# A change to a kernel

A Trainium2 kernel in raw Bass for eight cores. Each change is traced through the code before it is run; then its result is given, and at the end why.

## The inputs

From the reference program:

~~~python
kernel_name = 'mk_seq_preln_d1_jaxref_1024_4bc10d'
def setup_inputs(seed: int = 0):
    np.random.seed(seed)
    _w = jnp.asarray
    def _L0_attn_setup():
        import jax, jax.numpy as jnp
        import numpy as np
        B, T, C = (2, 2048, 1024)
        H, HS = (16, 64)
        key = jax.random.key(seed)
        k1, k2, k3, k4 = jax.random.split(key, 4)
        x = jax.random.normal(k1, (B, T, C), dtype=jnp.float32)
        w_qkv = jax.random.normal(k2, (H, 3 * HS, C), dtype=jnp.float32) * C ** (-0.5)
        w_proj = jax.random.normal(k3, (C, C), dtype=jnp.float32) * C ** (-0.5)
        b_proj = jax.random.normal(k4, (C,), dtype=jnp.float32) * 0.01
        return {'x': x, 'w_qkv': w_qkv, 'w_proj': w_proj, 'b_proj': b_proj}
    _L0_attn_in = _L0_attn_setup()
    def _L0_ffn_setup():
        import jax, jax.numpy as jnp
        import numpy as np
        D_IN, D_HID = (1024, 4096)
        def _ternary(key, shape):
            return jax.random.randint(key, shape, -1, 2).astype(jnp.float32)
        def _tlin(x, w, s):
            return jnp.einsum('bsi,oi->bso', x, w) * s
        key = jax.random.key(seed)
        ks = jax.random.split(key, 12)
        inv = lambda fan: 1.0 / np.sqrt(fan).astype(np.float32)
        return {'x': jax.random.normal(ks[0], (4, 2048, D_IN), dtype=jnp.float32), 'w1_w': _ternary(ks[1], (D_HID, D_IN)), 'w1_s': jax.random.uniform(ks[2], (D_HID,), dtype=jnp.float32) * inv(D_IN), 'w2_w': _ternary(ks[3], (D_HID, D_IN)), 'w2_s': jax.random.uniform(ks[4], (D_HID,), dtype=jnp.float32) * inv(D_IN), 'h1_w': _ternary(ks[5], (D_HID, D_HID)), 'h1_s': jax.random.uniform(ks[6], (D_HID,), dtype=jnp.float32) * inv(D_HID), 'h2_w': _ternary(ks[7], (D_HID, D_HID)), 'h2_s': jax.random.uniform(ks[8], (D_HID,), dtype=jnp.float32) * inv(D_HID), 'w3_w': _ternary(ks[9], (D_IN, D_HID)), 'w3_s': jax.random.uniform(ks[10], (D_IN,), dtype=jnp.float32) * inv(D_HID)}
    _L0_ffn_in = _L0_ffn_setup()
    _d = {
        "L0_attn_x": _L0_attn_in["x"],
        "L0_attn_w_qkv": _L0_attn_in["w_qkv"],
        "L0_attn_w_proj": _L0_attn_in["w_proj"],
        "L0_attn_b_proj": _L0_attn_in["b_proj"],
        "L0_ffn_w1_w": _L0_ffn_in["w1_w"],
        "L0_ffn_w1_s": _L0_ffn_in["w1_s"],
        "L0_ffn_w2_w": _L0_ffn_in["w2_w"],
        "L0_ffn_w2_s": _L0_ffn_in["w2_s"],
        "L0_ffn_h1_w": _L0_ffn_in["h1_w"],
        "L0_ffn_h1_s": _L0_ffn_in["h1_s"],
        "L0_ffn_h2_w": _L0_ffn_in["h2_w"],
        "L0_ffn_h2_s": _L0_ffn_in["h2_s"],
        "L0_ffn_w3_w": _L0_ffn_in["w3_w"],
        "L0_ffn_w3_s": _L0_ffn_in["w3_s"],
    }
    _x0 = _d["L0_attn_x"]
    _d["L0_attn_x"] = jax.random.normal(jax.random.fold_in(jax.random.key(seed), 1), (16, 2048, 1024), dtype=_x0.dtype)
    del _x0
    return _d
~~~

## The kernel

This version passes the check below. Parts that the changes do not touch are left out, as marked.

~~~python
from contextlib import ExitStack
import numpy as np
import concourse.bass as bass
import concourse.mybir as mybir
from concourse.bass_utils import run_bass_kernel_spmd
F32 = mybir.dt.float32
BF16 = mybir.dt.bfloat16
AF = mybir.ActivationFunctionType
ALU = mybir.AluOpType
AX = mybir.AxisListType
# ... lines 11 to 17 stand in the diff
        self.events, self.late, self.norms, self.fill = [], [], [], []
        for i in range(4):
            self.add("ld", 0, i)
        for item in self.prepare(0, NQT):
            self.add(*item)
        second = self.pass_of(1)
        for qc in range(NQC):
            side = []
            if qc + 1 < NQC:
                side += self.prepare(qc + 1, NQT)
            if qc == NQC - 1:
                for c in range(1, NQC):
                    side += self.qk(1, c) + second[c]
                for c in range(NQC):
                    side += self.qk(2, c)
                for tp in range(NQT // 4):
                    side += self.v(1, tp)
            elif qc == NQC - 2:
                side += self.qk(1, 0) + second[0]
            self.weave(0, self.main(qc), [side])
        for g in range(1, G):
            side, lns = [], []
# ... lines 40 to 45 stand in the diff
            if g // 2 + 1 < G // 2:
                half = NQT // 4
                for tp in range(half * (g % 2), half * (g % 2) + half):
                    self.fill.insert(3 * (tp % half) + 2, ("v", g // 2 + 1, tp))
            if g < NHP - 1 and B > 1:
                each = -(-NQT // (NHP - 3))
                tiles = range((g - 1) * each, min(g * each, NQT))
                lns = [("ld", 1, i) for i in tiles]
# ... lines 54 to 64 stand in the diff
            self.value(self.late.pop(0))
        for item in self.norms:
            self.add(*item)
        self.number, self.slot, self.before = {}, {}, {}
        last = {}
        holder, ended = [None, None, None], [0, 0]
        for at, e in enumerate(self.events):
# ... lines 72 to 78 stand in the diff
                ended[k] = len(self.events) if kind == "pj" else at
            elif kind == "res":
                ended[self.slot["pj", e[1], 0]] = at
            elif kind in ("q", "k", "v") and e[3] == 0:
                self.before[e] = holder[2]
                holder[2] = e
        self.total = last
    def add(self, *event):
        kind = event[0]
        self.events.append(event)
        if kind in ("q", "k", "v") and event[3] == 1:
# ... lines 90 to 95 stand in the diff
        return [(qc, h, kt) for h in range(2) for kt in range(4 * qc + 4)]
    def qk(self, g, tt):
        return [(kind, g, tt, c) for kind in ("q", "k") for c in range(2)]
    def v(self, vg, tp):
        return [("v", vg, tp, c) for c in range(2)]
    def first_pass(self, g, qc):
        out = [("s1", g, qt, kc) for qt in range(4 * qc, 4 * qc + 4) for kc in range(qc + 1)]
        return out + [("nm", g, qc)]
    def pass_of(self, g):
# ... lines 105 to 111 stand in the diff
        for i in range(4 * qc, 4 * qc + 4):
            if i + 4 < NQT:
# ... lines 114 to 122 stand in the diff
        done = [0] * len(streams)
        spare = max(0, len(self.fill) - 2 * self.NQC)
        pieces = []
        given = 0
        for n, (qc, h, kt) in enumerate(items):
            self.add("s2", g, qc, h, kt)
            self.late.append((g, qc, h, kt))
            for k, stream in enumerate(streams):
# ... lines 131 to 144 left out
            if len(self.late) > 3:
                last = self.value(self.late.pop(0))
# ... lines 147 to 160 left out
        g, qc, h, kt = item
# ... lines 162 to 169 left out
def build(cfg):
    B, T, C, H, DH, SW = (cfg[k] for k in ("B", "T", "C", "H", "DH", "SW"))
    NCC, NQT, NQC, NHP, TOK, ND = C // 128, T // 128, T // 512, H // 2, B * T, DH // 128
# ... lines 173 to 179 stand in the diff
    def inp(name, shape):
        return dt(name, shape, F32, kind="ExternalInput").ap()
    x_in = inp("x", [TOK, C])
    wqk_in = inp("wqkT", [NHP, 128, NCC * 256])
    wv_in = inp("wvT", [NHP // 2, 128, NCC * 256])
    wproj_in = inp("wprojT", [128, NCC * C])
    bproj_bc = inp("bproj_bc", [128, C])
# ... lines 187 to 192 left out
    ident_in = inp("ident", [128, 128])
    mask_in = inp("mask", [128, 128])
    out_hbm = dt("out", [TOK, C], F32, kind="ExternalOutput").ap()
    x1_hbm = dt("x1_scratch", [TOK, C], F32, kind="Internal").ap()
    oT_hbm = dt("oT_scratch", [NHP, 128, TOK], BF16, kind="Internal").ap()
    xn2_hbm = dt("xn2_scratch", [TOK, C], BF16, kind="Internal").ap()
# ... lines 199 to 206 left out
    def sb(name, n, dtype=BF16):
        a = nc.alloc_sbuf_tensor_at(name, [128, n], dtype, offset=at[0]).ap()
        at[0] = (at[0] + n * (2 if dtype == BF16 else 4) + 31) // 32 * 32
        return a
    ident, mask = sb("ident_s", 128), sb("mask_s", 128)
# ... lines 212 to 215 left out
    w3sv = sb("w3sv", NCC, F32)
    stats = [sb(f"stats{k}", 12, F32) for k in range(2)]
    mv = [sb(f"mv{k}", 2, F32) for k in range(4)]
# ... lines 219 to 225 stand in the diff
    QB = [sb("QB0", T)]
    wqk = [sb(f"wqk{k}", NCC * 256) for k in range(2)]
    wv = [sb(f"wv{k}", NCC * 256) for k in range(2)]
    QB += [sb(f"QB{k}", T) for k in range(1, 3)]
    KA, KB = ([sb(f"{n}{k}", T) for k in range(3)] for n in ("KA", "KB"))
    Vb = [sb(f"V{k}", NQT * 2 * 192) for k in range(2)]
    Pt = [sb(f"Pt{k}", 512) for k in range(8)]
    nmz = [sb(f"nmz{k}", 512) for k in range(2)]
# ... lines 234 to 238 left out
    xa = [sb(f"xa{k}", C, F32) for k in range(4)]
    xn = [sb(f"xn{k}", C) for k in range(2)]
    endA = at[0]
# ... lines 242 to 255 stand in the diff
    yT = [sb(f"yT{k}", SW, F32) for k in range(2)]
# ... lines 257 to 272 stand in the diff
    sps = [spair[:, :512], spair[:, 512:]]
    ops, fillb = opair[:, :512], opair[:, 512:]
    def sem(name):
        return st.enter_context(nc.semaphore(name))
    s_const, s_constf, s_half = sem("const_cast"), sem("const_loaded"), sem("half_set")
    s_zero, s_one = sem("zeros_set"), sem("ones_set")
    s_wqk = [sem(f"wqk_loaded{k}") for k in range(2)]
    s_wv = [sem(f"wv_loaded{k}") for k in range(2)]
    s_cw = {n: sem(f"{n}_cast") for n in ("w12", "h1", "h2", "w3")}
    s_xa = [sem(f"xa_loaded{k}") for k in range(4)]
# ... lines 283 to 288 stand in the diff
    s_nt, s_nr = sem("max_rows"), sem("max_rows_copied")
    s_s2, s_ex, s_av, s_o = sem("scores2"), sem("exp_done"), sem("value_step"), sem("value_done")
    s_n0 = sem("o_copied")
# ... lines 292 to 302 stand in the diff
    s_y, s_ye, s_yt = sem("w3_group"), sem("y_done"), sem("y_transposed")
    s_x2l = [sem(f"x2_loaded{k}") for k in range(2)]
    s_x2, s_out = sem("x2_ready"), sem("out_stored")
    def psum_free(t, event):
        before = plan.before[event]
        if before is None:
            return
        kind = before[0]
        if kind == "s1":
# ... lines 312 to 317 stand in the diff
            t.wait_ge(s_qe, 2 * num["qe", before[1], before[2]])
        elif kind == "k":
            t.wait_ge(s_ke, 2 * num["ke", before[1], before[2]])
        else:
            t.wait_ge(s_ve2, num["ve", before[1], before[2]])
# ... lines 323 to 336 stand in the diff
        p.wait_ge(s_half, 1)
        casts = []
        for n in range(0, ND, 4):
            casts.append(("w12", w12B[n:n + 4].rearrange("a p n -> (a p) n"),
                          w12_in[n:n + 4].rearrange("a p n -> (a p) n")))
        for name, to, of, count in (("h1", h1B, h1_in, ND), ("h2", h2B, h2_in, ND), ("w3", w3B, w3_in, NCC)):
# ... lines 343 to 349 stand in the diff
            if e[0] == "s2" and e[1] > started:
                g = started = e[1]
                if g == G - NHP:
                    p.wait_ge(s_k, num["ke", g - 1, NQC - 1])
                    p.wait_ge(s_v, num["ve", g // 2 - 1, NQT // 2 - 1])
                    p.dma_start(out=wprojS, in_=wproj_in, max_dma_last_dim=8192).then_inc(s_wp, 16)
            elif e[0] == "qe" and e[2] == 0 and 1 <= e[1] < G - 1:
                to = e[1] + 1
                p.wait_ge(s_k, num["ke", to - 2, NQC - 1])
                p.dma_start(out=wqk[to % 2], in_=wqk_in[to % NHP]).then_inc(s_wqk[to % 2], 16)
            elif e[0] == "ve" and e[2] == 0 and 1 <= e[1] < G // 2 - 1:
                to = e[1] + 1
                p.wait_ge(s_v, num["ve", to - 2, NQT // 2 - 1])
                p.dma_start(out=wv[to % 2], in_=wv_in[to % (NHP // 2)]).then_inc(s_wv[to % 2], 16)
            elif e[0] == "zero":
                set_zero(p, e[1])
            if e[0] == "s2" and e[1] > 0 and e[3:] in ((0, 0), (1, 0)) and e[2] >= NQC - 2:
                part = 2 * (e[2] - NQC + 2) + e[3] + 1
                upto = (4 * (e[1] - 1) + part) * early // (4 * (G - 1))
                if upto > given:
                    p.wait_ge(s_ex, num[e] - 4)
                for name, to, of in casts[given:upto]:
                    p.dma_start(out=to, in_=of, max_dma_last_dim=8192).then_inc(s_cw[name], 16)
                given = upto
            elif e[0] == "ln":
                ln_scale(p, e[1] * NQT + e[2])
# ... lines 376 to 382 stand in the diff
            elif e[0] == "pb":
                add_bias(p, e[1])
            elif e[0] == "pa":
                normalise_row(p, e[1])
        for oc in range(ND):
# ... lines 388 to 417 stand in the diff
        p.tensor_scalar(out=vare[n % 2], in0=mv[n % 4][:, 1:2], scalar1=1e-5, scalar2=None,
                        op0=ALU.add).then_inc(s_ve, 1)
        p.wait_ge(s_ve, n + 1)
        if n >= 2:
            p.wait_ge(s_ap, n - 1)
        p.tensor_tensor(out=rstd[n % 2], in0=vare[n % 2], in1=half, op=ALU.pow).then_inc(s_rs, 1)
    def ln_apply(eng, n, src, dst):
        eng.tensor_scalar(out=dst, in0=src, scalar1=mv[n % 4][:, 0:1], scalar2=rstd[n % 2],
                          op0=ALU.subtract, op1=ALU.mult).then_inc(s_ap, 1)
    def scale_out(p, event):
        g, qc = event[1:]
        u = g * NQC + qc
# ... lines 430 to 434 left out
    def sync_program(e):
        started = False
        for ev in plan.events:
            if ev[0] == "ld":
                n = ev[1] * NQT + ev[2]
                if n >= 4:
                    e.wait_ge(s_ap, n - 3)
                e.dma_start(out=xa[n % 4], in_=x_in[n * 128:(n + 1) * 128, :]).then_inc(s_xa[n % 4], 16)
            elif ev[0] == "ln" and not started:
                started = True
# ... lines 445 to 451 stand in the diff
                e.dma_start(out=xnT[b % 2].rearrange("p (cc x) -> p cc x", x=T)[:, :, i * 128:(i + 1) * 128],
                            in_=xn[n % 2], transpose=True).then_inc(s_xt[n % 2], 16)
            elif ev[0] == "n3":
                g, qc = ev[1:3]
                u = g * NQC + qc
                e.wait_ge(s_n3, num[ev])
                e.dma_start(out=oT_hbm[g % NHP][:, g // NHP * T + qc * 512: g // NHP * T + qc * 512 + 512],
                            in_=oT[u % 4]).then_inc(s_ot[u % 4], 16)
            elif ev[0] == "pl":
                q = ev[1]
                if q == 0:
                    e.wait_ge(s_ap, B * NQT)
                    for k in range(4):
                        e.wait_ge(s_ot[k], 16 * ((G - NHP) * NQC // 4))
                load_tile(e, q)
            elif ev[0] == "pa":
                q = ev[1]
                store_x1(e, q)
                e.wait_ge(s_ap, B * NQT + q + 1)
# ... lines 471 to 478 stand in the diff
        for s in range(NSW):
            for n in range(W12N):
                if s == 0 and n == 0:
                    e.wait_ge(s_cw["w12"], 16 * (ND // 4))
                if s == 0 and n == 2:
                    e.wait_ge(s_av, plan.total["av"])
                if n >= 3:
                    e.wait_ge(s_gb, (s * ND + 2 * (n - 2)) * TH)
                elif s > 0:
                    e.wait_ge(s_y, (s * NCC - 2 + n) * TH)
# ... lines 489 to 492 left out
                    for f in range(s * NCC - 3, s * NCC):
                        store_out(e, f)
# ... lines 495 to 513 stand in the diff
                for oc in range(ND):
                    u = layer * ND + oc
                    if u >= 3:
                        e.wait_ge(s_g, (s * 2 * ND + u - 2) * TH)
                    else:
                        e.wait_ge(s_gb, (s * ND + 2 * (W12N - 2 + u)) * TH)
# ... lines 520 to 523 left out
            if s == 0:
                e.wait_ge(s_cw["w3"], 16 * (NCC // 2))
            for oc in range(NCC):
                if oc >= 3:
                    e.wait_ge(s_y, (s * NCC + oc - 2) * TH)
                else:
                    e.wait_ge(s_g, (s * 2 * ND + 2 * ND - 2 + oc) * TH)
# ... lines 531 to 535 left out
                    store_out(e, s * NCC + oc - 3)
        for f in range(NSW * NCC - 3, NSW * NCC):
# ... lines 538 to 571 stand in the diff
            e.dma_start(out=x2v[:, :, k * C // 2:(k + 1) * C // 2],
                        in_=view[:, :, k * C // 2:(k + 1) * C // 2]).then_inc(s_x2l[k], 16)
    def store_out(e, f):
        s, oc = f // NCC, f % NCC
        e.wait_ge(s_x2, f + 1)
        view = out_hbm[s * SW:(s + 1) * SW, :].rearrange("(i p) c -> p i c", p=128)
        e.dma_start(out=view[:, :, oc * 128:(oc + 1) * 128],
                    in_=x2.rearrange("p (i c) -> p i c", c=C)[:, :, oc * 128:(oc + 1) * 128]).then_inc(s_out, 16)
    def proj_qk(t, kind, g, tt, c):
        b = g // NHP
        if c == 0:
            t.wait_ge(s_wqk[g % 2], 16 * (g // 2 + 1))
            ln_ready(t, b, 4 * tt + 3)
            psum_free(t, (kind, g, tt, 0))
        part = 0 if kind == "q" else 1
        for cc in range(c * (NCC // 2), (c + 1) * (NCC // 2)):
            m = t.matmul(fillb, wqk[g % 2][:, cc * 256 + part * 128: cc * 256 + part * 128 + 128],
                         xnT[b % 2][:, cc * T + tt * 512: cc * T + tt * 512 + 512],
                         start=(cc == 0), stop=(cc == NCC - 1))
        if c == 1:
            m.then_inc(s_q if kind == "q" else s_k, 1)
    def proj_v(t, vg, tp, c):
        b = vg * 2 // NHP
        tok = 2 * tp + c
        if c == 0:
            t.wait_ge(s_wv[vg % 2], 16 * (vg // 2 + 1))
            ln_ready(t, b, tok + 1)
            psum_free(t, ("v", vg, tp, 0))
        for cc in range(NCC):
            m = t.matmul(fillb[:, c * 256: c * 256 + 256],
                         xnT[b % 2][:, cc * T + tok * 128: cc * T + tok * 128 + 128],
# ... lines 603 to 608 stand in the diff
        diag = kc == qt // 4
        w = (qt % 4 + 1) * 128 if diag else 512
        t.wait_ge(s_qe, 2 * num["qe", g, qt // 4])
        t.wait_ge(s_ke, 2 * num["ke", g, qt // 4])
        psum_free(t, event)
        pair = ((QB[k3][64:128], KB[k3][64:128]), (QA[k3][0:64], KA[k3][0:64]))
        for i, (q, k) in enumerate(pair):
            m = t.matmul(slot(event)[:, i * 512: i * 512 + w], q[:, qt * 128:(qt + 1) * 128],
                         k[:, kc * 512: kc * 512 + w], start=True, stop=not diag)
        if diag:
            for i in range(2):
                m = t.matmul(slot(event)[:, i * 512 + w - 128: i * 512 + w], ident, mask,
# ... lines 621 to 623 left out
        g, qc = event[1:]
# ... lines 625 to 631 left out
    def scores2(t, event):
        g, qc, h, kt = event[1:]
# ... lines 634 to 643 left out
        if diag:
            m = t.matmul(sps[n % 2][:, :128], mask, ident, start=False, stop=True)
        m.then_inc(s_s2, 1)
    def values(t, event):
        g, qc, h, kt = event[1:]
        n = num["s2", g, qc, h, kt]
        last = kt == 4 * qc + 3
        off = max(0, kt - 4 * qc) * 128
        if kt == 0:
            if g * NQC + qc > 0:
                before = (g, qc - 1) if qc > 0 else (g - 1, NQC - 1)
                emptied = num["n0", g, qc, 0] if h == 1 else num[("n0",) + before + (1,)]
                t.wait_ge(s_n0, emptied)
                t.wait_ge(s_n1, emptied)
            elif h == 1:
                t.wait_ge(s_n0, 1)
                t.wait_ge(s_n1, 1)
            if g % 2 == 0 and qc == 0 and h == 0:
                t.wait_ge(s_one, 5)
            t.wait_ge(s_ve2, num["ve", g // 2, 2 * qc + 1])
        t.wait_ge(s_ex, n)
        v = Vb[g // 2 % 2][:, (kt * 2 + g % 2) * 192 + 64 * h:(kt * 2 + g % 2) * 192 + 64 * h + 128]
        m = t.matmul(ops[:, off:512], v, Pt[n % 8][:, :512 - off], start=(kt == 0), stop=last)
        m.then_inc(s_av, 1)
# ... lines 668 to 674 stand in the diff
            m.then_inc(s_pj, 1)
    def finish_group(t, f):
        to = spair if f % 2 == 0 else opair
        t.wait_ge(s_ye, (f + 1) * TH)
        if f >= 2:
            t.wait_ge(s_x2, f - 1)
        for i in range(NTC):
            m = t.transpose(to[:, i * 128:(i + 1) * 128], yT[f % 2][:, i * 128:(i + 1) * 128], identf)
# ... lines 683 to 685 left out
    def tensor_program(t):
        t.wait_ge(s_const, 32)
        for e in plan.events:
            if e[0] in ("q", "k"):
# ... lines 690 to 695 stand in the diff
                max_rows(t, e)
            elif e[0] == "s2":
# ... lines 698 to 700 left out
            elif e[0] == "pj":
                q, c = e[1:]
# ... lines 703 to 715 stand in the diff
                t.wait_ge(s_wf[nw % 3], 16 * (nw // 3 + 1))
                for o in range(2):
                    oc = 2 * n + o
# ... lines 719 to 725 stand in the diff
                                    t.wait_ge(s_si, (u - 1) * TH + th + 1)
                                else:
                                    t.wait_ge(s_hm, (u - 1) * TH + th + 1)
                            if oc == 0 and s > 0:
                                t.wait_ge(s_ye, s * NCC * TH)
                            for cc in range(NCC):
                                w = o * 2 * NCC * 128 + part * NCC * 128 + cc * 128
                                m = t.matmul(fb(2 * part + th), wf[nw % 3][:, w:w + 128],
                                             xln2[:, cc * SW + th * 512: cc * SW + th * 512 + 512],
                                             start=(cc == 0), stop=(cc == NCC - 1))
# ... lines 736 to 743 stand in the diff
                            for c in range(4):
                                proj_piece(t, spair, q, c)
# ... lines 746 to 748 left out
            for layer in range(2):
                src = hT if layer == 0 else gT
                for oc in range(ND):
                    u = (s * 2 + layer) * ND + oc
                    t.wait_ge(s_wf[nw % 3], 16 * (nw // 3 + 1))
                    if oc == 0:
                        if layer == 0:
                            t.wait_ge(s_hm, (s + 1) * ND * TH)
                        else:
                            t.wait_ge(s_ge, u * TH)
                    for th in range(TH):
                        if oc >= 2:
                            t.wait_ge(s_ge, (u - 2) * TH + th + 1)
# ... lines 762 to 765 left out
                        m.then_inc(s_g, 1)
                    nw += 1
            t.wait_ge(s_ge, (s + 1) * 2 * ND * TH)
            for oc in range(NCC):
                u = s * NCC + oc
                t.wait_ge(s_wf[nw % 3], 16 * (nw // 3 + 1))
                for th in range(TH):
                    if oc >= 2:
                        t.wait_ge(s_ye, (u - 2) * TH + th + 1)
# ... lines 775 to 783 left out
    def ln_stats(v, n, src):
# ... lines 785 to 788 left out
        if n >= 4:
            v.wait_ge(s_ap, n - 3)
        v.bn_aggr(mv[n % 4], stats[n % 2][:, :6 * NST]).then_inc(s_mv, 1)
    def part_max(v, event):
        g, qt, kc = event[1:]
        qc, j = qt // 4, qt % 4
        w = (j + 1) * 128 if kc == qc else 512
        pm = pmax[(g * NQC + qc) % 2]
        v.wait_ge(s_s1, num[event])
# ... lines 798 to 800 left out
    def row_max(v, event):
        g, qc = event[1:]
# ... lines 803 to 805 left out
        v.wait_ge(s_mx, num["s1", g, 4 * qc + 3, qc])
# ... lines 807 to 811 left out
        step, g, qc, h = event
# ... lines 813 to 826 left out
    def set_ones(v, k):
        v.wait_ge(s_zero, k + 1)
        v.memset(KA[k][64:65], 1.0)
        v.memset(KB[k][0:1], 1.0).then_inc(s_one, 1)
    def vector_program(v):
        for k in range(2):
            v.memset(Vb[k].rearrange("p (a x) -> p a x", x=192)[:, :, 64:128], 1.0).then_inc(s_one, 1)
        for e in plan.events:
            if e[0] == "ln":
                n = e[1] * NQT + e[2]
                v.wait_ge(s_xa[n % 4], 16 * (n // 4 + 1))
                ln_stats(v, n, xa[n % 4])
            elif e[0] == "la" and e[1] == 0:
# ... lines 840 to 846 stand in the diff
            elif e[0] == "s1":
                part_max(v, e)
# ... lines 849 to 852 left out
            elif e[0] == "res":
                residual(v, e[1], slot(("pj", e[1], 0)))
        for s in range(NSW):
            for oc in range(ND):
                for th in range(TH):
                    n = (s * ND + oc) * TH + th
                    if n == 0 or n == (ND - 4) * TH:
                        v.wait_ge(s_n3, G * NQC)
                        for k in range(4):
                            v.wait_ge(s_ot[k], 16 * (G * NQC // 4))
# ... lines 863 to 868 left out
                if s == 0:
                    for q in tiles_after(oc):
# ... lines 871 to 876 left out
    def final_add(v, f):
        s, oc = f // NCC, f % NCC
        v.wait_ge(s_yt, f + 1)
        v.wait_ge(s_x2l[oc // (NCC // 2)], 16 * (s + 1))
        cols = x2.rearrange("p (i c) -> p i c", c=C)[:, :, oc * 128:(oc + 1) * 128]
        v.tensor_tensor(out=cols, in0=(spair if f % 2 == 0 else opair).rearrange("p (i c) -> p i c", c=128)[:, :NTC],
                        in1=cols, op=ALU.add).then_inc(s_x2, 1)
# ... lines 884 to 891 stand in the diff
        ln_stats(v, B * NQT + q, x1(q))
    def scalar_program(a):
        for e in plan.events:
            if e[0] == "qe":
                g, tt = e[1:]
                a.wait_ge(s_q, num[e])
                if g >= 3:
                    a.wait_ge(s_s2, num["s2", g - 3, NQC - 1, 1, NQT - 1])
# ... lines 900 to 903 left out
            elif e[0] == "ke":
                g, tt = e[1:]
                a.wait_ge(s_k, num[e])
                if g < 3:
# ... lines 908 to 913 stand in the diff
                dst = Vb[vg % 2].rearrange("p (a h d) -> p a h d", h=3, d=64)[:, 4 * tp:4 * tp + 4, 0:3:2, :]
                a.wait_ge(s_v, num[e])
                if vg >= 2:
                    a.wait_ge(s_av, num["av", 2 * vg - 3, NQC - 1, 1, NQT - 1])
                a.copy(dst, src).then_inc(s_ve2, 1)
            elif e[0] == "nr":
                g, qc = e[1:]
                src = slot(("nt", g, qc))
                a.wait_ge(s_nt, num[e])
                a.copy(QB[g % 3][0:1, qc * 512:(qc + 1) * 512], src[0:1, 0:512]).then_inc(s_nr, 1)
                a.copy(QA[g % 3][64:65, qc * 512:(qc + 1) * 512], src[64:65, 0:512]).then_inc(s_nr, 1)
            elif e[0] == "n0":
# ... lines 926 to 931 left out
                a.copy(oc_[u % 2][o], ops[o]).then_inc(s_n0, 1)
# ... lines 933 to 941 left out
        a.wait_ge(s_av, plan.total["av"])
        for s in range(NSW):
            for oc in range(ND):
                for th in range(TH):
                    n = (s * ND + oc) * TH + th
                    a.wait_ge(s_ga, n + 1)
                    if n >= TH:
                        a.wait_ge(s_hm, n - TH + 1)
                    a.activation(out=silu[:, th * 512:(th + 1) * 512], in_=fb(th), func=AF.Silu,
                                 scale=w1sv[:, oc:oc + 1]).then_inc(s_si, 1)
            for layer in range(2):
                dst, scale = (gT, h1sv) if layer == 0 else (hT, h2sv)
                for oc in range(ND):
                    for th in range(TH):
                        n = ((s * 2 + layer) * ND + oc) * TH + th
                        a.wait_ge(s_g, n + 1)
# ... lines 958 to 965 stand in the diff
                                     in_=fb((oc % 2) * 2 + th), func=AF.Gelu,
                                     scale=scale[:, oc:oc + 1]).then_inc(s_ge, 1)
            for oc in range(NCC):
                for th in range(TH):
                    n = (s * NCC + oc) * TH + th
                    a.wait_ge(s_y, n + 1)
                    if n // TH >= 2:
                        a.wait_ge(s_yt, n // TH - 1)
# ... lines 974 to 982 left out
def make_inputs(cfg, full_inputs):
    B, T, C, H, DH = (cfg[k] for k in ("B", "T", "C", "H", "DH"))
    NCC, NHP, ND = C // 128, H // 2, DH // 128
# ... lines 986 to 994 left out
    ident = np.eye(128, dtype=np.float32)
# ... lines 996 to 1000 left out
    common = dict(
        ident=ident, mask=np.triu(np.ones((128, 128), dtype=np.float32), k=1) * -1.0e9,
# ... lines 1003 to 1016 left out
def kernel(L0_attn_x, L0_attn_w_qkv, L0_attn_w_proj, L0_attn_b_proj,
# ... lines 1018 to 1034 left out
    B, T, C = cfg["B"], cfg["T"], cfg["C"]
    outs = [r["out"].reshape(B, T, C) for r in res.results]
    return np.concatenate(outs, axis=0)
~~~

## The check

Each version is built for the chip and then run in the instruction-level simulator with its race detector on. The run must end, and the outputs must be finite and agree with the reference within bounds. A version can fail by a data race, a semaphore race, a deadlock, NaN or inf, wrong values, a read of memory that it has not written, or a refusal by the build. The simulator fills memory that was never written with NaN and refuses most reads of bytes that still belong to an earlier tile. The race detector takes semaphore waits and drains, with what follows from them, as order. Queue order serves between TensorE's matmuls and transposes, except in the row-tile case below; on another engine it does not order a compute instruction's write after an earlier compute instruction's read, whatever the distance. It also counts as data races, when nothing orders them, two engines on one PSUM bank and 32-partition quadrant, reads included; two matmuls from different row tiles of one tiling mode into one bank and quadrant; and two Pool instructions in which different Q7 cores both read or both write the same 16 partitions, the cores being counted from each operand's start partition. A wait on an engine's compute instruction covers its earlier compute instructions. Most reads of SBUF or PSUM bytes last written under another tensor's name are refused, padding included.

## Change 1, to the kernel above

~~~diff
--- before.py
+++ after.py
@@ -11,7 +11,7 @@
 def real_cfg():
     return dict(B=2, T=2048, C=1024, H=16, DH=4096, SW=1024)
 class Plan:
-    def __init__(self, B, T, NHP, NTC):
+    def __init__(self, B, T, NHP, NTC, dist):
         NQT, self.NQC = T // 128, T // 512
         NQC = self.NQC
         G = B * NHP
@@ -40,6 +40,9 @@
             if g + 1 < G:
                 for part in self.pass_of(g + 1):
                     side += part
+                side.insert(4, ("nt", g, NQC - 1))
+            else:
+                side = [None] * 4 + [("nt", g, NQC - 1)] + [None] * 40
             if g + 2 < G:
                 for tt in range(NQC):
                     self.fill += [("q", g + 2, tt), ("k", g + 2, tt)]
@@ -54,11 +57,14 @@
                 for i in tiles:
                     lns += [("ln", 1, i), ("la", 1, i)]
             late = []
-            if g >= G - NHP:
-                each = NTC // NHP
-                for i in range((g - G + NHP) * each, (g - G + NHP + 1) * each):
-                    late += [("pl", i), ("pb", i)] + [("pj", i, c) for c in range(4)] + [("pa", i)]
-                late = [None] * len(late) + late
+            tiles = dist(g)
+            if tiles:
+                late = [("pl", i) for i in tiles[:2]] + [None] * (20 if len(tiles) == 1 else 4)
+                for i in tiles:
+                    late += [("pb", i)] + [("pj", i, c) for c in range(4)]
+                    if i + 2 in tiles:
+                        late.append(("pl", i + 2))
+                    late += [("pa", i)]
             items = [x for qc in range(NQC) for x in self.main(qc)]
             self.weave(g, items, [side, lns, late])
         while self.late:
@@ -72,7 +78,7 @@
             kind = e[0]
             n = last[kind] = last.get(kind, 0) + 1
             self.number[e] = n
-            if kind in ("s1", "nt") or (kind == "pj" and e[2] == 0):
+            if kind in ("s1", "nt", "tr") or (kind == "pj" and e[2] == 0):
                 k = 0 if ended[0] <= ended[1] else 1
                 self.slot[e], self.before[e] = k, holder[k]
                 holder[k] = e
@@ -90,6 +96,8 @@
             self.events.append((kind + "e",) + event[1:3])
         if kind == "nt":
             self.events.append(("nr",) + event[1:])
+        if kind == "tr":
+            self.events.append(("te", event[1]))
         if kind == "pj" and event[2] == 3:
             self.events.append(("res", event[1]))
     def main(self, qc):
@@ -105,7 +113,6 @@
         parts = [self.first_pass(g, qc) for qc in range(self.NQC)]
         for qc in range(self.NQC - 1):
             parts[qc + 1].insert(4, ("nt", g, qc))
-        parts[-1].append(("nt", g, self.NQC - 1))
         return parts
     def prepare(self, qc, NQT):
         out = []
@@ -114,9 +121,10 @@
                 out.append(("ld", 0, i + 4))
             out.append(("ln", 0, i))
             if i > 4 * qc:
-                out.append(("la", 0, i - 1))
-        out.append(("la", 0, 4 * qc + 3))
-        out += [("zero", k) for k in ((0, 1), (2,))[qc]] if qc < 2 else []
+                out += [("la", 0, i - 1), ("tr", i - 1)]
+        out += [("la", 0, 4 * qc + 3), ("tr", 4 * qc + 3)]
+        if qc < 3:
+            out.append(("zero", qc))
         return (out + self.qk(0, qc) + self.v(0, 2 * qc) + self.v(0, 2 * qc + 1) + self.first_pass(0, qc)
                 + [("nt", 0, qc)])
     def weave(self, g, items, streams):
@@ -173,7 +181,14 @@
     G, NSW = B * NHP, TOK // SW
     NTC, TH = SW // 128, SW // 512
     NST, NOH = C // 512, C // 512
-    plan = Plan(B, T, NHP, SW // 128)
+    NA = NQT
+    def dist(g):
+        if g == G - 1:
+            return range(NTC, NA)
+        if g == G - 2:
+            return range(4, NTC)
+        return range(g - G + 6, g - G + 7) if g >= G - 6 else range(0)
+    plan = Plan(B, T, NHP, NTC, dist)
     num = plan.number
     nc = bass.Bass("TRN2", target_bir_lowering=False)
     dt = nc.dram_tensor
@@ -219,7 +234,7 @@
     vare = [sb(f"vare{k}", 1, F32) for k in range(2)]
     rstd = [sb(f"rstd{k}", 1, F32) for k in range(2)]
     bbc = sb("bbc", C, F32)
-    oTl = [sb(f"oTl{k}", NHP * 128) for k in range(2)]
+    oTl = [sb(f"oTl{k}", NHP * 128) for k in range(3)]
     phase0 = at[0]
     xnT = [sb(f"xnT{b}", NCC * T) for b in range(2)]
     QA = [sb(f"QA{k}", T) for k in range(3)]
@@ -242,14 +257,14 @@
     at[0] = phase0
     xln2 = sb("xln2", NCC * SW)
     g0 = at[0]
-    gT = sb("gT", max(ND * SW, NCC * C + 6 * C + 4 * C, 4 * SW + 2 * NTC * C))
+    gT = sb("gT", max(ND * SW, NCC * C + 6 * C + 6 * C, 4 * SW + 2 * NTC * C))
     wf = [sb(f"wf{k}", max(ND * 128, 4 * NCC * 128)) for k in range(3)]
     silu = sb("silu", SW)
     hT = sb("hT", ND * SW)
     endF = at[0]
     at[0] = g0
     wprojS = sb("wprojS", NCC * C)
-    xb2 = [sb(f"xb{k}", C, F32) for k in range(2)]
+    xb2 = [sb(f"xb{k}", C, F32) for k in range(3)]
     x12 = [sb(f"x1{k}", C, F32) for k in range(2)]
     xn22 = [sb(f"xn2{k}", C) for k in range(2)]
     at[0] = g0
@@ -257,16 +272,16 @@
     x2 = sb("x2", NTC * C, F32)
     assert max(endA, endF, at[0]) <= nc.sbuf_usable_end, (endA, endF, at[0], nc.sbuf_usable_end)
     W12N, NT = ND // 2, TOK // 128
-    PER = -(-(NT - NTC) // max(1, ND - 8))
+    PER = -(-(NT - NA) // max(1, ND - 8))
     def xb(q):
-        return xa[q % 2] if q < NTC else xb2[q % 2]
+        return xa[q % 2] if q < NA else xb2[(q - NA) % 3]
     def x1(q):
-        return xa[2 + q % 2] if q < NTC else x12[q % 2]
+        return xa[2 + q % 2] if q < NA else x12[q % 2]
     def xn2(q):
-        return xn[q % 2] if q < NTC else xn22[q % 2]
+        return xn[q % 2] if q < NA else xn22[q % 2]
     def tiles_after(oc):
-        first = NTC + (oc - 2) * PER
-        return range(max(NTC, first), min(max(NTC, first + PER), NT)) if oc >= 2 else range(0)
+        first = NA + (oc - 2) * PER
+        return range(first, min(first + PER, NT)) if oc >= 2 else range(0)
     ring = [st.enter_context(nc.psum_tensor(f"ring{k}", [128, 1024], F32)).ap() for k in range(2)]
     spair = st.enter_context(nc.psum_tensor("spair", [128, 1024], F32)).ap()
     opair = st.enter_context(nc.psum_tensor("opair", [128, 1024], F32)).ap()
@@ -283,6 +298,7 @@
     s_st, s_mv = sem("ln_stats"), sem("ln_mean_var")
     s_ve, s_rs, s_ap = sem("ln_var_eps"), sem("ln_rstd"), sem("ln_applied")
     s_xt = [sem(f"xnT_written{k}") for k in range(2)]
+    s_tr, s_te = sem("xn_transposed"), sem("xnT_copied")
     s_q, s_k, s_v = sem("q_chunk"), sem("k_chunk"), sem("v_pair")
     s_qe, s_ke, s_ve2 = sem("q_copied"), sem("k_copied"), sem("v_copied")
     s_s1, s_mx, s_nm = sem("scores1"), sem("part_max"), sem("row_max")
@@ -292,11 +308,14 @@
     s_n1, s_rc, s_n2, s_n3 = sem("l_transposed"), sem("l_recip"), sem("r_transposed"), sem("o_normalised")
     s_ot = [sem(f"oT_stored{k}") for k in range(4)]
     s_xb, s_bb = [sem(f"xb_loaded{k}") for k in range(2)], sem("xb_biased")
-    s_ol, s_wp = [sem(f"oT_loaded{k}") for k in range(2)], sem("wproj_cast")
+    s_ol, s_wp = [sem(f"oT_loaded{k}") for k in range(3)], sem("wproj_cast")
+    s_xb2 = [sem(f"xb_late_loaded{k}") for k in range(3)]
     s_pj, s_x1 = sem("proj_tile"), sem("x1_ready")
     s_x1s = [sem(f"x1_stored{k}") for k in range(2)]
     s_xs = [sem(f"xn2_stored{k}") for k in range(2)]
-    s_xt2 = sem("xln2_written")
+    s_x1p = [sem(f"x1_late_stored{k}") for k in range(2)]
+    s_xsp = [sem(f"xn2_late_stored{k}") for k in range(2)]
+    s_xt2 = [sem(f"xln2_written{k}") for k in range(2)]
     s_wf = [sem(f"wf_loaded{k}") for k in range(3)]
     s_ga, s_gb, s_si, s_hm = sem("w1_group"), sem("w2_group"), sem("silu_done"), sem("h_done")
     s_g, s_ge = sem("h12_group"), sem("h12_gelu")
@@ -312,6 +331,8 @@
             t.wait_ge(s_mx, num[before])
         elif kind == "nt":
             t.wait_ge(s_nr, 2 * num["nr", before[1], before[2]])
+        elif kind == "tr":
+            t.wait_ge(s_te, before[1] + 1)
         elif kind == "pj":
             t.wait_ge(s_x1, before[1] + 1)
         elif kind == "q":
@@ -323,14 +344,17 @@
     def slot(event):
         return ring[plan.slot[event]]
     def ln_ready(t, b, last):
-        n = b * NQT + last + 1
+        if b == 0:
+            t.wait_ge(s_te, last + 1)
+            return
+        n = (b - 1) * NQT + last + 1
         t.wait_ge(s_xt[0], 16 * ((n + 1) // 2))
         t.wait_ge(s_xt[1], 16 * (n // 2))
     def pool_program(p):
+        p.dma_start(out=ident, in_=ident_in).then_inc(s_const, 16)
         p.dma_start(out=wqk[0], in_=wqk_in[0]).then_inc(s_wqk[0], 16)
+        p.dma_start(out=mask, in_=mask_in).then_inc(s_const, 16)
         p.dma_start(out=wv[0], in_=wv_in[0]).then_inc(s_wv[0], 16)
-        p.dma_start(out=ident, in_=ident_in).then_inc(s_const, 16)
-        p.dma_start(out=mask, in_=mask_in).then_inc(s_const, 16)
         p.dma_start(out=wqk[1], in_=wqk_in[1]).then_inc(s_wqk[1], 16)
         p.dma_start(out=wv[1], in_=wv_in[1]).then_inc(s_wv[1], 16)
         p.memset(half, -0.5).then_inc(s_half, 1)
@@ -343,7 +367,7 @@
             for n in range(0, count, 2):
                 casts.append((name, to[n:n + 2].rearrange("a p n -> (a p) n"),
                               of[n:n + 2].rearrange("a p n -> (a p) n")))
-        early = ND // 4 + ND // 2 + ND // 4
+        early = len(casts)
         started = -1
         given = 0
         for e in plan.events:
@@ -376,7 +400,10 @@
             elif e[0] == "la" and e[1] > 0:
                 n = e[1] * NQT + e[2]
                 p.wait_ge(s_rs, n + 1)
-                p.wait_ge(s_xt[n % 2], 16 * (n // 2))
+                if n < NQT + 2:
+                    p.wait_ge(s_tr, NQT)
+                else:
+                    p.wait_ge(s_xt[n % 2], 16 * ((n - NQT) // 2))
                 ln_apply(p, n, xa[n % 4], xn[n % 2])
             elif e[0] == "n3":
                 scale_out(p, e)
@@ -388,30 +415,40 @@
             for q in tiles_after(oc):
                 add_bias(p, q)
                 normalise_row(p, q)
-        for k, (name, to, of) in enumerate(casts[given:]):
-            p.wait_ge(s_g, TH * (2 * k + 1))
-            p.dma_start(out=to, in_=of, max_dma_last_dim=8192).then_inc(s_cw[name], 16)
+                p.wait_ge(s_x1, q + 1)
+                p.dma_start(out=x1_hbm[q * 128:(q + 1) * 128, :], in_=x1(q)).then_inc(s_x1p[q % 2], 16)
+                p.wait_ge(s_ap, B * NQT + q + 1)
+                p.dma_start(out=xn2_hbm[q * 128:(q + 1) * 128, :], in_=xn2(q)).then_inc(s_xsp[q % 2], 16)
+        for k in range(2):
+            p.wait_ge(s_x1p[k], 16 * ((NT - NA) // 2))
+            p.wait_ge(s_xsp[k], 16 * ((NT - NA) // 2))
     def set_zero(p, k):
         p.memset(QA[k], 0.0)
         p.memset(QB[k], 0.0)
         p.memset(KA[k], 0.0)
-        if k < 2:
-            p.memset(nmz[k], 0.0)
+        if k == 0:
+            p.memset(nmz[0], 0.0)
+            p.memset(nmz[1], 0.0)
         p.memset(KB[k], 0.0).then_inc(s_zero, 1)
     def add_bias(p, q):
         p.wait_ge(s_constf, 16 * 7)
-        p.wait_ge(s_xb[q % 2], 16 * (q // 2 + 1))
+        if q < NA:
+            p.wait_ge(s_xb[q % 2], 16 * (q // 2 + 1))
+        else:
+            p.wait_ge(s_xb2[(q - NA) % 3], 16 * ((q - NA) // 3 + 1))
         p.tensor_tensor(out=xb(q), in0=xb(q), in1=bbc, op=ALU.add).then_inc(s_bb, 1)
     def normalise_row(p, q):
         n = B * NQT + q
         ln_scale(p, n)
         p.wait_ge(s_rs, n + 1)
-        if q == 0 or q == 1:
-            p.wait_ge(s_xt[q % 2], 16 * (B * NQT // 2))
-        elif q < NTC:
-            p.wait_ge(s_xt2, 16 * (q - 1))
-        elif q >= NTC + 2:
+        if q < 2:
+            p.wait_ge(s_xt[q % 2], 16 * ((B - 1) * NQT // 2))
+        elif q < NTC + 2:
+            p.wait_ge(s_xt2[q % 2], 16 * (q // 2))
+        elif q < NA:
             p.wait_ge(s_xs[q % 2], 16 * ((q - NTC) // 2))
+        elif q >= NA + 2:
+            p.wait_ge(s_xsp[q % 2], 16 * ((q - NA) // 2))
         ln_apply(p, n, x1(q), xn2(q))
     def ln_scale(p, n):
         p.wait_ge(s_mv, n + 1)
@@ -445,7 +482,7 @@
                 for dst, src in ((identf, ident_in), (w1sv, w1s), (w2sv, w2s), (h1sv, h1s), (h2sv, h2s),
                                  (w3sv, w3s), (bbc, bproj_bc)):
                     e.dma_start(out=dst, in_=src).then_inc(s_constf, 16)
-            elif ev[0] == "la":
+            elif ev[0] == "la" and ev[1] > 0:
                 b, i = ev[1:]
                 n = b * NQT + i
                 e.wait_ge(s_ap, n + 1)
@@ -471,8 +508,11 @@
                 if q == 0:
                     e.wait_ge(s_v, num["ve", (G - NHP) // 2 - 1, NQT // 2 - 1])
                     e.wait_ge(s_k, num["ke", G - NHP - 1, NQC - 1])
-                e.dma_start(out=xln2.rearrange("p (cc x) -> p cc x", x=SW)[:, :, q * 128:(q + 1) * 128],
-                            in_=xn2(q), transpose=True).then_inc(s_xt2, 16)
+                if q < NTC:
+                    e.dma_start(out=xln2.rearrange("p (cc x) -> p cc x", x=SW)[:, :, q * 128:(q + 1) * 128],
+                                in_=xn2(q), transpose=True).then_inc(s_xt2[q % 2], 16)
+                else:
+                    e.dma_start(out=xn2_hbm[q * 128:(q + 1) * 128, :], in_=xn2(q)).then_inc(s_xs[q % 2], 16)
         nw = 0
         e.wait_ge(s_k, plan.total["ke"])
         e.wait_ge(s_v, plan.total["ve"])
@@ -495,19 +535,14 @@
                 if s == 0 and n == 2:
                     for k in range(4):
                         e.wait_ge(s_ot[k], 16 * (G * NQC // 4))
-                    e.wait_ge(s_pj, NTC)
-                    load_tile(e, NTC)
-                    load_tile(e, NTC + 1)
-                    for q in tiles_after(2):
-                        prelude_tile(e, q)
-                if s == 0 and n >= 2:
-                    for oc in (2 * n - 1, 2 * n):
-                        if oc > 2:
-                            for q in tiles_after(oc):
-                                prelude_tile(e, q)
+                    for q in range(NA, NA + 3):
+                        load_tile(e, q)
+                if s == 0 and n >= 3:
+                    for q in range(NA + 2 * n - 3, min(NA + 2 * n - 1, NT)):
+                        load_tile(e, q)
             if s == 0:
-                for q in tiles_after(ND - 1):
-                    prelude_tile(e, q)
+                for q in range(NA + 2 * W12N - 3, NT):
+                    load_tile(e, q)
             for layer, (name, src) in enumerate((("h1", h1B), ("h2", h2B))):
                 if s == 0:
                     e.wait_ge(s_cw[name], 16 * (ND // 2))
@@ -538,34 +573,39 @@
             store_out(e, f)
         e.wait_ge(s_out, 16 * NSW * NCC)
     def load_tile(e, q):
-        if q >= 2:
-            e.wait_ge(s_pj, q - 1)
+        if q >= 3:
+            e.wait_ge(s_pj, q - 2)
+        if 2 <= q < NA:
             e.wait_ge(s_x1, q - 1)
-        e.dma_start(out=oTl[q % 2].rearrange("p (h x) -> p h x", x=128),
-                    in_=oT_hbm[:, :, q * 128:(q + 1) * 128].rearrange("h p x -> p h x")).then_inc(s_ol[q % 2], 16)
-        e.dma_start(out=xb(q), in_=x_in[q * 128:(q + 1) * 128, :]).then_inc(s_xb[q % 2], 16)
+        elif q >= NA + 3:
+            e.wait_ge(s_x1, q - 2)
+        e.dma_start(out=oTl[q % 3].rearrange("p (h x) -> p h x", x=128),
+                    in_=oT_hbm[:, :, q * 128:(q + 1) * 128].rearrange("h p x -> p h x")).then_inc(s_ol[q % 3], 16)
+        e.dma_start(out=xb(q), in_=x_in[q * 128:(q + 1) * 128, :]).then_inc(
+            s_xb[q % 2] if q < NA else s_xb2[(q - NA) % 3], 16)
     def store_x1(e, q):
         e.wait_ge(s_x1, q + 1)
         e.dma_start(out=x1_hbm[q * 128:(q + 1) * 128, :], in_=x1(q)).then_inc(s_x1s[q % 2], 16)
-    def prelude_tile(e, q):
-        store_x1(e, q)
-        if q + 2 < NT:
-            load_tile(e, q + 2)
-        e.wait_ge(s_ap, B * NQT + q + 1)
-        e.dma_start(out=xn2_hbm[q * 128:(q + 1) * 128, :], in_=xn2(q)).then_inc(s_xs[q % 2], 16)
     def load_xln2(e, s):
         e.wait_ge(s_gb, s * ND * TH)
-        last = (s + 1) * NTC - NTC
+        last = (s + 1) * NTC
         for k in range(2):
-            e.wait_ge(s_xs[k], 16 * (last // 2))
+            if last <= NA:
+                e.wait_ge(s_xs[k], 16 * ((last - NTC) // 2))
+            else:
+                e.wait_ge(s_xsp[k], 16 * ((last - NA) // 2))
         for i in range(NTC):
             q = s * NTC + i
             e.dma_start(out=xln2.rearrange("p (cc x) -> p cc x", x=SW)[:, :, i * 128:(i + 1) * 128],
-                        in_=xn2_hbm[q * 128:(q + 1) * 128, :], transpose=True).then_inc(s_xt2, 16)
+                        in_=xn2_hbm[q * 128:(q + 1) * 128, :], transpose=True).then_inc(s_xt2[q % 2], 16)
     def load_x2(e, s):
         e.wait_ge(s_g, (s + 1) * 2 * ND * TH)
+        last = (s + 1) * NTC
         for k in range(2):
-            e.wait_ge(s_x1s[k], 16 * ((s + 1) * NTC // 2))
+            if last <= NA:
+                e.wait_ge(s_x1s[k], 16 * (last // 2))
+            else:
+                e.wait_ge(s_x1p[k], 16 * ((last - NA) // 2))
         view = x1_hbm[s * SW:(s + 1) * SW, :].rearrange("(i p) c -> p i c", p=128)
         x2v = x2.rearrange("p (i c) -> p i c", c=C)
         for k in range(2):
@@ -603,6 +643,14 @@
                          wv[vg % 2][:, cc * 256:(cc + 1) * 256], start=(cc == 0), stop=(cc == NCC - 1))
         if c == 1:
             m.then_inc(s_v, 1)
+    def turn_rows(t, event):
+        i = event[1]
+        t.wait_ge(s_ap, i + 1)
+        psum_free(t, event)
+        to = slot(event).bitcast(BF16)
+        for cc in range(NCC):
+            m = t.transpose(to[:, cc * 128:(cc + 1) * 128], xn[i % 2][:, cc * 128:(cc + 1) * 128], ident)
+        m.then_inc(s_tr, 1)
     def scores1(t, event):
         g, qt, kc = event[1:]
         k3 = g % 3
@@ -668,7 +716,7 @@
     def proj_piece(t, to, q, c):
         oh, half = c // 2, c % 2
         for cc in range(half * (NCC // 2), (half + 1) * (NCC // 2)):
-            m = t.matmul(to[:, oh * 512:(oh + 1) * 512], oTl[q % 2][:, cc * 128:(cc + 1) * 128],
+            m = t.matmul(to[:, oh * 512:(oh + 1) * 512], oTl[q % 3][:, cc * 128:(cc + 1) * 128],
                          wprojS[:, cc * C + oh * 512: cc * C + oh * 512 + 512],
                          start=(cc == 0), stop=(cc == NCC - 1))
         if c == 3:
@@ -690,6 +738,8 @@
                 proj_qk(t, *e)
             elif e[0] == "v":
                 proj_v(t, *e[1:])
+            elif e[0] == "tr":
+                turn_rows(t, e)
             elif e[0] == "s1":
                 scores1(t, e)
             elif e[0] == "nt":
@@ -703,13 +753,12 @@
                 if c == 0:
                     if q == 0:
                         t.wait_ge(s_wp, 16)
-                    t.wait_ge(s_ol[q % 2], 16 * (q // 2 + 1))
+                    t.wait_ge(s_ol[q % 3], 16 * (q // 3 + 1))
                     psum_free(t, e)
                 proj_piece(t, slot(("pj", q, 0)), q, c)
         t.wait_ge(s_mx, plan.total["s1"])
         t.wait_ge(s_nr, 2 * plan.total["nr"])
-        t.wait_ge(s_x1, NTC)
-        t.wait_ge(s_xt2, 16 * NTC)
+        t.wait_ge(s_x1, NA)
         nw = 0
         for s in range(NSW):
             for n in range(W12N):
@@ -719,7 +768,8 @@
                     u = s * ND + oc
                     for th in range(TH):
                         if oc == 0 and th == 0:
-                            t.wait_ge(s_xt2, 16 * (s + 1) * NTC)
+                            for k in range(2):
+                                t.wait_ge(s_xt2[k], 16 * ((s + 1) * NTC // 2))
                         for part in range(2):
                             if u > 0:
                                 if part == 0:
@@ -736,8 +786,8 @@
                             m.then_inc(s_ga if part == 0 else s_gb, 1)
                     if s == 0:
                         for q in tiles_after(oc):
-                            t.wait_ge(s_ol[q % 2], 16 * (q // 2 + 1))
-                            if q == NTC:
+                            t.wait_ge(s_ol[q % 3], 16 * (q // 3 + 1))
+                            if q == NA:
                                 t.wait_ge(s_ex, plan.total["s2"])
                             else:
                                 t.wait_ge(s_x1, q)
@@ -840,7 +890,7 @@
                 n = e[2]
                 v.wait_ge(s_rs, n + 1)
                 if n >= 2:
-                    v.wait_ge(s_xt[n % 2], 16 * (n // 2))
+                    v.wait_ge(s_tr, n - 1)
                 ln_apply(v, n, xa[n % 4], xn[n % 2])
             elif e[0] == "zero":
                 set_ones(v, e[1])
@@ -884,8 +934,11 @@
     def residual(v, q, src):
         v.wait_ge(s_pj, q + 1)
         v.wait_ge(s_bb, q + 1)
+        if 2 <= q < NA:
+            v.wait_ge(s_x1s[q % 2], 16 * (q // 2))
+        elif q >= NA + 2:
+            v.wait_ge(s_x1p[q % 2], 16 * ((q - NA) // 2))
         if q >= 2:
-            v.wait_ge(s_x1s[q % 2], 16 * (q // 2))
             v.wait_ge(s_ap, B * NQT + q - 1)
         v.tensor_tensor(out=x1(q), in0=src[:, :C], in1=xb(q), op=ALU.add).then_inc(s_x1, 1)
         v.wait_ge(s_x1, q + 1)
@@ -908,6 +961,11 @@
                     a.wait_ge(s_one, 3 + g)
                 a.copy(KA[g % 3][0:64, tt * 512:(tt + 1) * 512], fillb[0:64]).then_inc(s_ke, 1)
                 a.copy(KB[g % 3][64:128, tt * 512:(tt + 1) * 512], fillb[64:128]).then_inc(s_ke, 1)
+            elif e[0] == "te":
+                i = e[1]
+                a.wait_ge(s_tr, i + 1)
+                a.copy(xnT[0].rearrange("p (cc x) -> p cc x", x=T)[:, :, i * 128:(i + 1) * 128],
+                       slot(("tr", i)).bitcast(BF16)[:, :C].rearrange("p (cc x) -> p cc x", x=128)).then_inc(s_te, 1)
             elif e[0] == "ve":
                 vg, tp = e[1:]
                 src = fillb.rearrange("p (a h d) -> p a h d", h=2, d=64)
@@ -958,8 +1016,8 @@
                         if n % (2 * ND * TH) == 0:
                             a.wait_ge(s_ap, B * NQT + NT)
                             for k in range(2):
-                                a.wait_ge(s_x1s[k], 16 * (NT // 2))
-                                a.wait_ge(s_xs[k], 16 * ((NT - NTC) // 2))
+                                a.wait_ge(s_x1p[k], 16 * ((NT - NA) // 2))
+                                a.wait_ge(s_xsp[k], 16 * ((NT - NA) // 2))
                             a.wait_ge(s_yt, s * NCC)
                             a.wait_ge(s_out, 16 * s * NCC)
                         a.activation(out=dst[:, oc * SW + th * 512: oc * SW + th * 512 + 512],
~~~

### Trace

1. Hunks in order.
- Plan: `dist` gives late tiles per g; `("nt", g, NQC-1)` moves into the weave of g; new events `tr`/`te` use ring slots.
- `prepare` adds `tr` and issues one `("zero", qc)` for qc 0, 1, 2. Formerly it was `((0, 1), (2,))[qc]`.
- `NA = 16`; three `oTl`, three `xb2`; gT's minimum grows; `tiles_after` starts at NA.
- Semaphores: `s_tr`, `s_te`, `s_xb2`, `s_x1p`, `s_xsp`; `s_ol` has 3 entries, `s_xt2` 2.
- Pool: constant loads reordered, all casts early, late x1/xn2 stores moved here, `set_zero` does both nmz at k=0.
- Sync: batch 0 loses its transposing DMA; loads and waits are renumbered.
- Tensor: `turn_rows`; waits renumbered. Vector: `la` waits `s_tr`; `residual` waits split. Scalar: `te` copies PSUM to xnT[0].

2. Is `turn_rows` legal? The slot is [128, 1024] F32, so bitcast gives 2048 bf16 columns. Eight transposes fill columns 0 to 1023, which is 2048 bytes, one bank. Runs are 128 long, even and word-aligned, which is the case where the Trainium skill's PSUM page says each element of a 2-byte transpose lands at its own address. `ident` is bf16 and `t.wait_ge(s_const, 32)` covers both constant loads, whatever their new order. Legal.

3. Are the ring and xn ordered for `tr`? The next holder of the slot waits `t.wait_ge(s_te, before[1] + 1)`. For xn, la(2) waits `s_tr >= 1`, so tr(0) has read xn[0]; la(15) waits 14, so tr(13) is done. Pool's la(1,0) waits `s_tr >= 16`. proj_qk for tt=0 waits `s_te >= 4`, for tt=3 waits 16. Ordered.

4. The `zero` events are now spread. Who consumes them? `set_ones(v, k)` waits `s_zero >= k + 1` and adds 1 to `s_one`. The vector program starts by adding 2 through the two Vb memsets. So `s_one` is 3 after zero 0, 4 after zero 1, and 5 only after zero 2.
Scalar's `ke` waits `s_one >= 3 + g`: 3 for g=0, 4 for g=1, 5 for g=2. qk(1,0) is woven at qc=2 and qk(2,c) at qc=3, after prepare(1) and prepare(2). Those waits suit the new spread.
There is another consumer, in `values`, which the diff leaves as it was: `if g % 2 == 0 and qc == 0 and h == 0: t.wait_ge(s_one, 5)`, under `if kt == 0`. For g=0 this stops TensorE at event av(0,0,0,0) until zero 2 has been processed. Where is zero 2 now?

5. Event order. `prepare(0, NQT)` runs outright and holds zero 0. Then qc=0: `side += self.prepare(1, NQT)`, which holds zero 1, woven with `main(0)`, whose items are h=0 kt=0..3 and h=1 kt=0..3, eight in all. Each item adds s2 and appends to `late`; `if len(self.late) > 3` pops a value. So at the fourth item, av(0,0,0,0) enters the event list, inside the qc=0 weave.
prepare(2), with zero 2, is a side of the qc=1 weave. Every one of its events follows av(0,0,0,0). Before the change, zero 2 stood in prepare(1), whose stream was in the qc=0 weave.

6. Does a later position matter, since Pool and Vector could run ahead of TensorE? Vector goes through `plan.events` in order. Before it reaches zero 2 it must do la(0,8) to la(0,11) of prepare(2).
la n waits `v.wait_ge(s_tr, n - 1)`: la(11) needs `s_tr >= 10`, meaning tr(0) to tr(9). tr(8) and tr(9) are in prepare(2), hence behind av(0,0,0,0) on TensorE. The old wait was on `s_xt`, a DMA of Sync, which did not depend on TensorE.
Vector also has the first-pass maxima of prepare(1) ahead of zero 2: `part_max` waits `s_s1 >= num[event]`, and any of those scores placed after the fourth item of `main(0)` also stand behind TensorE's stop.
Pool could run `set_zero(2)` only after its own ln_scale for tiles 8 to 11, fed by vector's statistics.

7. Can `s_one` reach 5 otherwise? Printed increments are the two Vb memsets and one per `set_ones`; `set_ones` is called on `zero` events alone. Before zero 2 the maximum is 2 + 2 = 4. An increment in omitted lines cannot be excluded, but 5 equals 2 plus three zeros exactly.
The cycle: TensorE at av(0,0,0,0) waits `s_one >= 5`; that needs Vector past la(0,11); that needs tr(9) on TensorE, which is queued behind av(0,0,0,0). It closes on every schedule.

8. Remaining places, briefly.
- The moved nt: nt(g,3) comes at side index 4, before nm(g+1,0) and well before the qc=3 scores of g (item 48 of 80). Order of nt stays monotone.
- Late tiles: g=10..13 give 0..3, g=14 gives 4..7, g=15 gives 8..15; all belong to batch 0, whose oT stores `pl` 0 waits for.
- oTl: q=3 waits `s_pj >= 1`, so tile 0 is out of oTl[0]. xb2: q=19 waits `s_x1 >= 17`, tile 16 consumed.
- xn: q=8 waits `s_xt2[0] >= 64` (tiles 0, 2, 4, 6); q=10 waits `s_xs[0] >= 16` (tile 8); q=18 waits `s_xsp[0] >= 16` (tile 16).
- Space in gT: 8C + 6C + 6C = 20480 elements, below ND*SW = 32768, so only oTl's 2 KiB is growth; the total cannot be formed from printed lines.

9. Weighing: buffers and renumbered semaphores hold as traced. The moved zero 2 against the unchanged `t.wait_ge(s_one, 5)`, joined with the new `s_tr` wait, should stop TensorE, Vector and then the rest early in group 0. No other fault was found ahead of it. The forecast is a deadlock.

Verdict before the run: it deadlocks (chance of passing: 4 in 100).

### Result

The version deadlocked.

~~~text
DeadlockException: Deadlock detected!
simulate(): machine quiescent with 5 timeline(s) still parked — deadlock:
  Core 0: DVE waits for PE, PE waits for DVE.
  Core 0: DVE is stuck at I-38124 (EventSemaphore, just before kernel.py:849): scores1 (Sem132) is 4 and must be >= 5. PE I-393 (Matmult, kernel.py:664) would add 1, but comes 76 instructions after I-317, where PE is stuck; 635 more instructions would add to it.
  Core 0: PE is stuck at I-317 (EventSemaphore, just before kernel.py:714): ones_set (Sem104) is 4 and must be >= 5. DVE I-38192 (Memset, kernel.py:880) would add 1, but comes 68 instructions after I-38124, where DVE is stuck.
  Core 0: PL is stuck at I-50134 (EventSemaphore, just before kernel.py:455): ln_mean_var (Sem118) is 8 and must be >= 9. DVE I-38153 (BNStatsAggregate, kernel.py:841) would add 1, but comes 29 instructions after I-38124, where DVE is stuck; 55 more instructions would add to it.
  Core 0: SP is stuck at I-48855 (EventSemaphore, just before kernel.py:479): ln_applied (Sem121) is 8 and must be >= 9. PL I-50215 (TensorScalarPtr, kernel.py:462) would add 1, but comes 81 instructions after I-50134, where PL is stuck; 55 more instructions would add to it.
  Core 0: ACT is stuck at I-41847 (EventSemaphore, just before kernel.py:998): scores2 (Sem137) is 4 and must be >= 5. PE I-323 (Matmult, kernel.py:693) would add 1, but comes 6 instructions after I-317, where PE is stuck; 1275 more instructions would add to it.
~~~

## Trying a fix

Steps 4 to 7 found this. TensorE's ones_set is 4 of 5 in `values`; DVE's scores1 is 4 of 5 in `part_max`. A repair can ask only for the two Vb memsets, counts 1 and 2; `ke` already asks `3 + g` for the KA and KB ones, so the zeros stay spread.

~~~diff
--- before.py
+++ after.py
@@ -708,5 +708,5 @@
                 t.wait_ge(s_n1, 1)
             if g % 2 == 0 and qc == 0 and h == 0:
-                t.wait_ge(s_one, 5)
+                t.wait_ge(s_one, 2)
             t.wait_ge(s_ve2, num["ve", g // 2, 2 * qc + 1])
         t.wait_ge(s_ex, n)
~~~

The two Vb memsets open the vector program, so count 2 arrives without TensorE and the cycle opens. `scores1` waits for `s_ke`, whose copies wait for `3 + g`, so the padded rows stay ordered. Later increments come from the same engine, after the counted ones. No buffer or total changes. What remains is a fault hidden behind this early stop, in the late tiles or their stores; steps 3 and 8 argue against one, so a pass is likely. Chance of passing: 79 in 100.

The patched version passed the check.

The run confirms that no second fault stood behind the stop: the late tiles and their stores pass in the simulator too, though no run tested their hunks alone, and the patched version was not run on a chip. The patch cures the fault. It keeps the spread zeros and takes back no part of the change. The printed lines show no other place to mend: the `ke` wait asks for `3 + g` only while `g < 3`.

## Why change 1 failed

Each increment that a wait for a total asks for, whether or not its own reads need it, must be reachable by the engine that adds it without a later step of the engine that waits. This follows from each engine's walk through `plan.events` in order.

Before the change, `("zero", 2)` stood in prepare(1), ahead of the scores there, so Vector could raise the fifth count without a later TensorE step. That position made a wait for 5 harmless.

A chip would hang too: the waits are in the program, and the Trainium skill's page on debugging hangs lists unsatisfiable semaphore waits as a cause.

The trace in hindsight. The forecast of a deadlock was right. Steps 4, 5 and 7 decided it, with the first-pass scores that step 6 names. Of the two blockers in step 6, those scores come first; the `s_tr` wait of la(0,11), which step 7 used to close the cycle, lies further on and was not reached. Step 7's doubt about an unseen increment is settled by the count at the stop. How the weave spreads the side events rested on left-out lines, but zero 2's place in a later weave did not. The first stop left step 8's closures for the late tiles open; the patched version passed with those lines unchanged.

To carry over. When a producing event is moved later in a shared in-order event list, look up every wait on its semaphore whose total asks for its increment, including unchanged ones, and check that no engine must pass such a wait before the producer's engine can reach the event. The rule comes from the code: each engine walks `plan.events` in order.
